# A change to a kernel

A Trainium2 kernel in Tile for eight cores. Each change is traced through the code before it is run; then its result is given, and at the end why.

## The inputs

From the reference program:

~~~python
kernel_name = 'mk_adj_ffn_d1_adj_r2_c0cf47'
_drawn_inputs = setup_float32
def setup_float32(seed: int=0):
    np.random.seed(seed)
    _w = jnp.asarray
    def _rec_inputs():
        import jax
        import jax.numpy as jnp
        _gk = jax.random.key(0)
        x = 7.22e-05 + 1 * jax.random.normal(jax.random.fold_in(_gk, 1), (64, 128, 512), jnp.float32)
        _a = jax.random.bernoulli(jax.random.fold_in(_gk, 2), 0.125, (64, 128, 128))
        _a = jnp.logical_or(_a, jnp.swapaxes(_a, -1, -2))
        _a = jnp.logical_or(_a, jnp.eye(128, dtype=bool))
        _af = _a.astype(jnp.float32)
        _af = _af * jax.random.uniform(jax.random.fold_in(_gk, 3), (64, 128, 128), jnp.float32, 0.05, 4.42607)
        adj = _af
        return (x, adj)
    x, adj = _rec_inputs()
    def _L0_gnn_setup():
        import jax, jax.numpy as jnp
        import numpy as np
        NUM_HEADS = 16
        key = jax.random.key(0)
        ks = jax.random.split(key, 7)
        B, N, D = (16, 256, 512)
        return {'x': jax.random.normal(ks[0], (B, N, D), dtype=jnp.float32), 'spatial_encoding': jax.random.normal(ks[1], (B, N, N), dtype=jnp.float32), 'edge_encoding': jax.random.normal(ks[2], (B, N, N), dtype=jnp.float32), 'Wq': jax.random.normal(ks[3], (D, D), dtype=jnp.float32) * D ** (-0.5), 'Wk': jax.random.normal(ks[4], (D, D), dtype=jnp.float32) * D ** (-0.5), 'Wv': jax.random.normal(ks[5], (D, D), dtype=jnp.float32) * D ** (-0.5), 'Wo': jax.random.normal(ks[6], (D, D), dtype=jnp.float32) * D ** (-0.5)}
    _L0_gnn_all = _L0_gnn_setup()
    _L0_gnn_in = {k: v for k, v in _L0_gnn_all.items() if k in ('Wq', 'Wk', 'Wv', 'Wo')}
    del _L0_gnn_all
    def _L0_ffn_setup():
        import jax, jax.numpy as jnp
        import numpy as np
        B, S, D, E, K = (4, 1024, 512, 8, 2)
        EPS, W_THRES, TEMP = (0.0001, 0.1, 1.0)
        key = jax.random.key(0)
        k1, k2, k3, k4, k5 = jax.random.split(key, 5)
        x = jax.random.normal(k1, (B, S, D), dtype=jnp.float32)
        gate_W = jax.random.normal(k2, (D, E), dtype=jnp.float32) * 0.02
        gate_b = jnp.zeros((E,), dtype=jnp.float32)
        expert_W = jax.random.normal(k3, (E, D, D), dtype=jnp.float32) * 0.02
        expert_b = jnp.zeros((E, D), dtype=jnp.float32)
        return {'x': x, 'gate_W': gate_W, 'gate_b': gate_b, 'expert_W': expert_W, 'expert_b': expert_b}
    _L0_ffn_all = _L0_ffn_setup()
    _L0_ffn_in = {k: v for k, v in _L0_ffn_all.items() if k in ('gate_W', 'gate_b', 'expert_W', 'expert_b')}
    del _L0_ffn_all
    return {'x': x, 'adj': adj, 'L0_gnn_Wq': _L0_gnn_in['Wq'], 'L0_gnn_Wk': _L0_gnn_in['Wk'], 'L0_gnn_Wv': _L0_gnn_in['Wv'], 'L0_gnn_Wo': _L0_gnn_in['Wo'], 'L0_ffn_gate_W': _L0_ffn_in['gate_W'], 'L0_ffn_gate_b': _L0_ffn_in['gate_b'], 'L0_ffn_expert_W': _L0_ffn_in['expert_W'], 'L0_ffn_expert_b': _L0_ffn_in['expert_b']}
def setup_float32(seed=0):
    import zlib
    import numpy as np
    out = dict(_drawn_inputs(seed))
    spreads = {'L0_ffn_gate_b': (0.0, 0.1), 'L0_ffn_expert_b': (0.0, 0.1)}
    factors = {}
    for name, (base, spread) in spreads.items():
        noise = np.random.default_rng([zlib.crc32(name.encode()), seed]).standard_normal(out[name].shape)
        drawn = base * np.exp(spread * noise) if base else spread * noise
        out[name] = jnp.asarray(drawn.astype(out[name].dtype))
    for name, factor in factors.items():
        out[name] = (out[name] * factor).astype(out[name].dtype)
    return out
def setup_inputs():
    return {k: jnp.asarray(v).astype(jnp.bfloat16) for k, v in setup_float32(0).items()}
~~~

## The kernel

This version passes the check below.

~~~python
import numpy as np
import ml_dtypes
from concourse import mybir
import concourse.bass as bass
from concourse.libnrt import (
    PhysicalAddress,
    get_dma_mask_from_physical,
    logical_to_physical_core_id,
)
BF = mybir.dt.bfloat16
F32 = mybir.dt.float32
U32 = mybir.dt.uint32
ALU = mybir.AluOpType
ACT = mybir.ActivationFunctionType
AX = mybir.AxisListType
ENG = mybir.EngineType
NB = 8
EPS = 1e-4
WTH = 0.1
def input_shard_spec():
    m = ("core_a", "core_b", "hbm")
    return {"x": (m, None, None), "adj": (m, None, None)}
def kernel(tc, ins, outs):
    nc = tc.nc
    out = outs[0]
    x, adj = ins["x"], ins["adj"]
    pid_sp = nc.sync.partition_id()
    is0 = pid_sp == 0
    bf = ml_dtypes.bfloat16
    ident_np = np.eye(128, dtype=np.float32).astype(bf)
    sel_np = np.zeros((128, 4, 128), np.float32)
    for i in range(4):
        for g in range(4):
            sel_np[32 * i + g, g, :] = 1.0
    blk_np = np.zeros((128, 32), np.float32)
    for p in range(128):
        blk_np[p, p % 32] = 2.0
    const_np = np.concatenate(
        [ident_np, blk_np.astype(bf), sel_np.reshape(128, 512).astype(bf)], axis=1
    )
    const_d = nc.inline_tensor(const_np)
    with (
        tc.tile_pool(name="cst", bufs=1) as cst,
        tc.tile_pool(name="sb", bufs=2) as sb,
        tc.tile_pool(name="small", bufs=2) as sm,
        tc.tile_pool(name="psS", bufs=1, space=bass.MemoryType.PSUM) as psS,
        tc.tile_pool(name="psM", bufs=1, space=bass.MemoryType.PSUM) as psM,
        tc.tile_pool(name="psF", bufs=1, space=bass.MemoryType.PSUM) as psF,
        tc.tile_pool(name="psT", bufs=1, space=bass.MemoryType.PSUM) as psT,
        tc.tile_pool(name="psO", bufs=1, space=bass.MemoryType.PSUM) as psO,
    ):
        const = cst.tile([128, 672], BF, name="const")
        xs = [cst.tile([128, 2, 512], BF, name=f"xs{p}") for p in range(4)]
        adjs = cst.tile([128, NB, 128], BF, name="adjs")
        adjR = [cst.tile([128, 4, 4, 128], BF, name=f"adjR{h}") for h in range(2)]
        adjT = [None] * NB
        wraw = [cst.tile([128, 4, 512], BF, name=f"wraw{i}") for i in range(3)]
        wraw.append(wraw[0])
        wT = [cst.tile([128, 4, 512], BF, name=f"wT{i}") for i in range(4)]
        ew = [cst.tile([128, 4, 512], BF, name=f"ew{e}") for e in range(8)]
        eb = cst.tile([8, 512], BF, name="eb")
        gw = cst.tile([128, 4, 8], BF, name="gw")
        gb = cst.tile([1, 8], BF, name="gb")
        ones1 = cst.tile([1, 128], BF, name="ones1")
        recv = cst.tile([128, NB, 7, 512], BF, name="recv")
        xnT = [cst.tile([128, 4, 256], BF, name=f"xnT{p}") for p in range(2)] * 2
        QT = [cst.tile([128, 4, 256], BF, name=f"QT{p}") for p in range(3)]
        KT = [cst.tile([128, 4, 256], BF, name=f"KT{p}") for p in range(3)]
        QT.append(QT[0])
        KT.append(KT[0])
        V = [cst.tile([128, 16, 33], BF, name=f"V{b}") for b in range(NB)]
        negm = [cst.tile([128, 4, 32], BF, name=f"negm{i}") for i in range(2)]
        iota8 = cst.tile([128, 8], F32, name="iota8")
        nhalf = cst.tile([128, 2], F32, name="nhalf")
        tph = psT.tile([128, 2, 512], BF, name="tph")
        ob = psO.tile([128, 512], F32, name="ob")
        tn = [0]
        def tp_tile():
            tn[0] += 1
            return tph[:, tn[0] % 2, :]
        ident = const[:, 0:128]
        blk = const[:, 128:160].unsqueeze(1).to_broadcast([128, 4, 32])
        sel = const[:, 160:672].rearrange("p (g m) -> p g m", g=4)
        W = [ins["L0_gnn_Wq"], ins["L0_gnn_Wk"], ins["L0_gnn_Wv"], ins["L0_gnn_Wo"]]
        xr = x.rearrange("(p b) n d -> p n b d", b=2)
        def wload(eng, i):
            eng.dma_start(wraw[i][:], W[i].rearrange("(c p) d -> p c d", p=128))
        nc.sync.dma_start(xs[0][:], xr[0])
        nc.scalar.dma_start(const[:], const_d[:, :])
        wload(nc.sync, 0)
        wload(nc.scalar, 1)
        nc.sync.dma_start(xs[1][:], xr[1])
        nc.sync.dma_start(adjs[:], adj.rearrange("b n m -> n b m"))
        wload(nc.sync, 2)
        nc.sync.dma_start(xs[2][:], xr[2])
        nc.sync.dma_start(xs[3][:], xr[3])
        nc.sync.dma_start(gw[:], ins["L0_ffn_gate_W"].rearrange("(c p) e -> p c e", p=128))
        nc.sync.dma_start(gb[:], ins["L0_ffn_gate_b"].rearrange("(o e) -> o e", o=1))
        nc.sync.dma_start(eb[:], ins["L0_ffn_expert_b"][:, :])
        for e in range(8):
            nc.sync.dma_start(
                ew[e][:], ins["L0_ffn_expert_W"][e].rearrange("(c p) f -> p c f", p=128)
            )
        nc.gpsimd.memset(nhalf[:], -0.5)
        for t in negm:
            nc.vector.memset(t[:], 0.0)
        for b in range(NB):
            nc.gpsimd.memset(V[b][:, :, 32:33], 1.0)
        nc.gpsimd.memset(ones1[:], 1.0)
        nc.gpsimd.iota(iota8[:], pattern=[[1, 8]], base=0, channel_multiplier=0,
                       allow_small_or_imprecise_dtypes=True)
        with tc.collective(
            replica_groups=[list(range(8))], shared_outs=[recv[:]], sems=NB
        ) as cc:
            def ln_stats(srcs, tag):
                n = len(srcs)
                mv = sm.tile([128, n, 2], F32, name="mv", tag="mv" + tag)
                rs = sm.tile([128, n], F32, name="rs", tag="rs" + tag)
                for q, src in enumerate(srcs):
                    st = sm.tile([128, 6], F32, name="bnst", tag="bnst" + tag)
                    nc.vector.bn_stats(st[:], src)
                    nc.vector.bn_aggr(mv[:, q, :], st[:])
                nc.gpsimd.tensor_scalar(rs[:], mv[:, :, 1], 1e-5, None, op0=ALU.add)
                nc.gpsimd.tensor_tensor(rs[:], rs[:], nhalf[:, 0:n], op=ALU.pow)
                return mv, rs
            def ln_apply(dst, src, mv, rs, q):
                nc.vector.tensor_scalar(
                    dst, src, mv[:, q, 0:1], rs[:, q:q + 1],
                    op0=ALU.subtract, op1=ALU.mult,
                )
            def transpose4(dst, src, eng=None):
                ps = tp_tile().rearrange("p (k n) -> p k n", k=4)
                for k in range(4):
                    nc.tensor.transpose(ps[:, k, :], src[:, k * 128:(k + 1) * 128], ident)
                nc.scalar.copy(dst, ps)
            wn = [0]
            def wtrans(i):
                for hf in range(2):
                    ps = psS.tile([128, 2, 512], BF, name="wtp", tag=f"S{wn[0] % 4}")
                    for kk in range(2):
                        kd = 2 * hf + kk
                        for c in range(4):
                            nc.tensor.transpose(
                                ps[:, kk, c * 128:(c + 1) * 128],
                                wraw[i][:, c, kd * 128:(kd + 1) * 128], ident,
                            )
                    if wn[0] % 2:
                        nc.vector.tensor_copy(wT[i][:, 2 * hf:2 * hf + 2, :], ps[:])
                    else:
                        nc.scalar.copy(wT[i][:, 2 * hf:2 * hf + 2, :], ps[:])
                    wn[0] += 1
            def ln1(p):
                mv, rs = ln_stats([xs[p][:, q, :] for q in range(2)], "a")
                xns = []
                for q in range(2):
                    xn = sb.tile([128, 512], BF, name="xn", tag="xn")
                    ln_apply(xn[:], xs[p][:, q, :], mv, rs, q)
                    xns.append(xn)
                return [
                    (lambda q=q: transpose4(xnT[p][:, :, q * 128:(q + 1) * 128], xns[q]))
                    for q in range(2)
                ]
            def mm_tile(tag=None):
                if tag is None:
                    return psM.tile([128, 512], F32, name="mm", tag="mm")
                return psS.tile([128, 512], F32, name="mms", tag=tag)
            def proj_qk(p, i, oo, tag=None, dve=False):
                ps = mm_tile(tag)
                for q in range(2):
                    o = 2 * oo + q
                    for k in range(4):
                        nc.tensor.matmul(
                            ps[:, q * 256:(q + 1) * 256],
                            wT[i][:, k, o * 128:(o + 1) * 128],
                            xnT[p][:, k, :], start=(k == 0), stop=(k == 3),
                        )
                d = (QT, KT)[i][p][:, 2 * oo:2 * oo + 2, :]
                pr = ps[:].rearrange("p (q t) -> p q t", q=2)
                if dve:
                    nc.vector.tensor_scalar(
                        d, pr, 512.0 ** -0.5 if i == 0 else 1.0, None, op0=ALU.mult)
                else:
                    nc.scalar.activation(
                        d, pr, ACT.Copy, scale=512.0 ** -0.5 if i == 0 else 1.0)
            def proj_v(b, tag=None):
                ps = mm_tile(tag)
                p, q = divmod(b, 2)
                for k in range(4):
                    nc.tensor.matmul(
                        ps[:], xnT[p][:, k, q * 128:(q + 1) * 128], wT[2][:, k, :],
                        start=(k == 0), stop=(k == 3),
                    )
                nc.scalar.copy(V[b][:, :, 0:32], ps[:].rearrange("p (h d) -> p h d", h=16))
            def proj(p):
                r = []
                for i in range(2):
                    for oo in range(2):
                        r.append(lambda i=i, oo=oo: proj_qk(p, i, oo))
                for q in range(2):
                    r.append(lambda q=q: proj_v(2 * p + q))
                return r
            def adj_t(b, tag=None):
                ps = mm_tile(tag)
                for j in range(4):
                    for i in range(4):
                        nc.tensor.matmul(
                            ps[32 * i:32 * i + 32, j * 128:(j + 1) * 128],
                            adjs[:, b, 32 * j:32 * j + 32], ident,
                            start=True, stop=True, tile_position=(0, 32 * i),
                            skip_group_check=True,
                        )
                adjT[b] = sb.tile([128, 4, 128], BF, name="adjT", tag="adjT", bufs=3)
                nc.scalar.copy(adjT[b][:].rearrange("p j n -> p (j n)"), ps[:])
            def adj_r(hf, j, tag=None):
                ps = mm_tile(tag)
                for i in range(4):
                    nc.tensor.matmul(
                        ps[32 * i:32 * i + 32, :], ident[:, 32 * j:32 * j + 32],
                        adjs[:, 4 * hf:4 * hf + 4, :].rearrange("p b m -> p (b m)"),
                        start=True, stop=True, tile_position=(0, 32 * i),
                        skip_group_check=True,
                    )
                nc.scalar.copy(adjR[hf][:, j].rearrange("p b m -> p (b m)"), ps[:])
            def score_mm(T, b, bias, lh, rh, nmT=None):
                p, q = divmod(b, 2)
                ts = slice(q * 128, (q + 1) * 128)
                for j in range(4):
                    for i in range(4):
                        r = slice(32 * i, 32 * i + 32)
                        nc.tensor.matmul(
                            T[i][:, :, 32 * j:32 * j + 32], bias[r, j, :], blk[r],
                            start=(j == 0), stop=True, tile_position=(32 * i, 0),
                            skip_group_check=(j > 0),
                        )
                for g in range(4):
                    for i in range(4):
                        r = slice(32 * i, 32 * i + 32)
                        nc.tensor.matmul(
                            T[i][:, g, :], lh[p][r, g, ts], rh[p][r, g, ts],
                            start=False, stop=True, tile_position=(32 * i, 0),
                            skip_group_check=True,
                        )
                if nmT is not None:
                    for g in range(4):
                        for i in range(4):
                            r = slice(32 * i, 32 * i + 32)
                            nc.tensor.matmul(
                                T[i][:, g, :], sel[r, g, :], nmT[r, :],
                                start=False, stop=True, tile_position=(32 * i, 0),
                                skip_group_check=True,
                            )
            def score_tiles(name):
                return [psS.tile([128, 4, 128], F32, name=f"{name}{i}", tag=f"S{i}")
                        for i in range(4)]
            def scores(b):
                S = score_tiles("S")
                score_mm(S, b, adjT[b], QT, KT)
                for i in range(4):
                    nc.vector.tensor_reduce(
                        negm[b % 2][:, i, 0:4], S[i][:], axis=AX.X, op=ALU.max, negate=True
                    )
            def max_t(b):
                ps = tp_tile()[:, 0:128]
                nc.tensor.transpose(
                    ps, negm[b % 2][:].rearrange("p a c -> p (a c)"), ident)
                nmT = sb.tile([128, 128], BF, name="nmT", tag="nmT")
                nc.scalar.copy(nmT[:], ps)
                return nmT
            def scores_t(b, nmT):
                ST = score_tiles("ST")
                score_mm(ST, b, adjR[b // 4][:, :, b % 4, :], KT, QT, nmT)
                PT = []
                for i in range(4):
                    t = sb.tile([128, 4, 128], BF, name="PT", tag=f"PT{i}")
                    nc.scalar.activation(t[:], ST[i][:], ACT.Exp)
                    PT.append(t)
                return PT
            def pv(b, PT, hf, oN):
                nm = negm[b % 2]
                o = ob[:, 0:264].rearrange("p (i g d) -> p i g d", i=2, g=4)
                for ii in range(2):
                    for g in range(4):
                        h = 4 * g + 2 * hf + ii
                        nc.tensor.matmul(
                            o[:, ii, g, :], PT[2 * hf + ii][:, g, :], V[b][:, h, :],
                            start=True, stop=True,
                        )
                rr = sm.tile([128, 2, 4], F32, name="rr", tag="rr")
                mk = sm.tile([128, 2, 4], F32, name="mk", tag="mk")
                nc.vector.reciprocal(rr[:], o[:, :, :, 32])
                nc.vector.scalar_tensor_tensor(
                    mk[:], o[:, :, :, 32], 128.0, nm[:, 2 * hf:2 * hf + 2, 0:4],
                    op0=ALU.not_equal, op1=ALU.logical_or,
                )
                nc.vector.tensor_tensor(rr[:], rr[:], mk[:], op=ALU.mult)
                nc.vector.tensor_tensor(
                    oN[:, :, 2 * hf:2 * hf + 2, :].rearrange("p g i d -> p i g d"),
                    o[:, :, :, 0:32],
                    rr[:].unsqueeze(3).to_broadcast([128, 2, 4, 32]), op=ALU.mult,
                )
            def out_proj(b, oT):
                ps = mm_tile()
                for k in range(4):
                    nc.tensor.matmul(ps[:], oT[:, k, :], wT[3][:, k, :],
                                     start=(k == 0), stop=(k == 3))
                x2 = sb.tile([128, 512], BF, name="x2", tag="x2")
                nc.vector.tensor_tensor(x2[:], ps[:], xs[b // 2][:, b % 2, :], op=ALU.add)
                mv, rs = ln_stats([x2[:]], "b")
                x2n = sb.tile([128, 512], BF, name="x2n", tag="x2n")
                ln_apply(x2n[:], x2[:], mv, rs, 0)
                return x2, x2n
            def gate_mm(x2T):
                gp = ob[:, 264:272]
                nc.tensor.matmul(gp, ones1[:], gb[:], start=True, stop=False)
                for k in range(4):
                    nc.tensor.matmul(gp, x2T[:, k, :], gw[:, k, :],
                                     start=False, stop=(k == 3))
                return gp
            def gate(gp):
                s = sm.tile([128, 8], F32, name="s", tag="s")
                nc.vector.tensor_scalar(s[:], gp, EPS, None, op0=ALU.max)
                t8 = sm.tile([128, 8], F32, name="t8", tag="t8")
                i8 = sm.tile([128, 8], U32, name="i8", tag="i8")
                nc.vector.max(t8[:], s[:])
                d8 = sm.tile([128, 8], F32, name="d8", tag="d8")
                nc.vector.tensor_scalar(d8[:], t8[:], t8[:, 0:1], None, op0=ALU.subtract)
                e8 = sm.tile([128, 8], F32, name="e8", tag="e8")
                es = sm.tile([128, 1], F32, name="es", tag="es")
                nc.scalar.activation(e8[:], d8[:], ACT.Exp, accum_out=es[:])
                nc.vector.max_index(i8[:], t8[:], s[:])
                oh = sm.tile([128, 2, 8], F32, name="oh", tag="oh")
                nc.vector.tensor_tensor(
                    oh[:], iota8[:].unsqueeze(1).to_broadcast([128, 2, 8]),
                    i8[:, 0:2].unsqueeze(2).to_broadcast([128, 2, 8]), op=ALU.is_equal)
                ri = sm.tile([128, 1], F32, name="ri", tag="ri")
                nc.vector.reciprocal(ri[:], es[:])
                w2 = sm.tile([128, 2], F32, name="w2", tag="w2")
                wt = sm.tile([128, 1], F32, name="wt", tag="wt")
                nc.vector.tensor_scalar(w2[:], e8[:, 0:2], ri[:], WTH, op0=ALU.mult, op1=ALU.max)
                nc.vector.scalar_tensor_tensor(
                    wt[:], w2[:, 0:1], w2[:, 1:2], w2[:, 0:1], op0=ALU.add, op1=ALU.bypass)
                rt = sm.tile([128, 1], F32, name="rt", tag="rt")
                nc.vector.reciprocal(rt[:], wt[:])
                nc.vector.tensor_scalar(w2[:], w2[:], rt[:], 0.5, op0=ALU.mult, op1=ALU.mult)
                c1 = sm.tile([128, 8], F32, name="c1", tag="c1")
                cb = sm.tile([128, 8], BF, name="cb", tag="cb")
                nc.vector.tensor_scalar(c1[:], oh[:, 0, :], w2[:, 0:1], None, op0=ALU.mult)
                nc.vector.scalar_tensor_tensor(
                    cb[:], oh[:, 1, :], w2[:, 1:2], c1[:], op0=ALU.mult, op1=ALU.add)
                return cb
            def comb_scale(cb, x2T):
                ct = tp_tile()[0:8, 0:128]
                nc.tensor.transpose(ct, cb[:], ident)
                cT = sb.tile([8, 128], BF, name="cT", tag="cT")
                nc.scalar.copy(cT[:], ct)
                xe = []
                for hf in range(2):
                    ps = mm_tile()
                    for q in range(4):
                        e = 4 * hf + q
                        nc.tensor.matmul(
                            ps[:, q * 128:(q + 1) * 128],
                            cb[:, e:e + 1].to_broadcast([128, 128]), ident,
                            start=True, stop=True)
                    cB = sb.tile([128, 4, 128], BF, name="cB", tag="cB")
                    nc.scalar.copy(cB[:].rearrange("p e n -> p (e n)"), ps[:])
                    t = sb.tile([128, 4, 4, 128], BF, name="xe", tag=f"xe{hf}")
                    nc.vector.tensor_tensor(
                        t[:], x2T[:].unsqueeze(1).to_broadcast([128, 4, 4, 128]),
                        cB[:].unsqueeze(2).to_broadcast([128, 4, 4, 128]), op=ALU.mult)
                    xe.append(t)
                return cT, xe
            def ffn(b, x2, cT, xe):
                st = {}
                def piece(e):
                    if e == 0:
                        st["ps"] = psF.tile([128, 512], F32, name="ff", tag="ff")
                        nc.tensor.matmul(st["ps"][:], cT[:], eb[:], start=True, stop=False)
                    ps = st["ps"]
                    for k in range(4):
                        nc.tensor.matmul(
                            ps[:], xe[e // 4][:, e % 4, k, :], ew[e][:, k, :],
                            start=False, stop=(e == 7 and k == 3))
                    if e == 7:
                        ot = sb.tile([128, 512], BF, name="ot", tag="ot")
                        nc.vector.tensor_tensor(ot[:], ps[:], x2[:], op=ALU.add)
                        nc.sync.dma_start(out[b], ot[:])
                        send(b, ot)
                return [lambda e=e: piece(e) for e in range(8)]
            def rank0_store(b):
                nc.sync.dma_start(
                    out.rearrange("(r b) n d -> n b r d", r=8)[:, b, 1:8, :],
                    recv[:, b], cond=is0, cond_hint=True,
                )
            def send(b, ot):
                for arm in tc.SwitchCoreId([ENG.Pool], n=256):
                    r = arm.logical % 8
                    base = arm.logical - r
                    node = arm.node_id_4 & 1
                    dst = logical_to_physical_core_id(base, node, trn_type="TRN2")
                    if r == 0:
                        if b > 0:
                            if b == 1:
                                cc.wait_entry_barrier(synchronizes=[recv[:]])
                            tot = 0
                            for q in range(1, 8):
                                src = logical_to_physical_core_id(
                                    base + q, node, trn_type="TRN2")
                                tot += bin(get_dma_mask_from_physical(src, dst)).count("1")
                            cc.wait_inc(cc.sems[b - 1], tot, acquire=[recv[:, b - 1]])
                    elif b < NB:
                        me = arm.pa.phys
                        pa = PhysicalAddress.from_phys(dst)
                        cc.remote_dma(
                            recv[:, b, r - 1, :], ot[:], remote_sem=cc.sems[b],
                            pid=pa.pnc, routing_id=pa.rid,
                            dma_engine_mask=get_dma_mask_from_physical(me, dst),
                        )
                if b > 0:
                    rank0_store(b - 1)
            fill = []
            def filler(n):
                for _ in range(n):
                    if fill:
                        fill.pop(0)()
            tr = ln1(0)
            wtrans(0)
            for f in tr:
                f()
            tr1 = ln1(1)
            proj_qk(0, 0, 0, "S2")
            proj_qk(0, 0, 1, "S3", dve=True)
            wtrans(1)
            proj_qk(0, 1, 0, "S0")
            proj_qk(0, 1, 1, "S1", dve=True)
            adj_t(0, "S2")
            fill += [lambda j=j: adj_r(0, j) for j in range(4)]
            wload(nc.sync, 3)
            wtrans(2)
            proj_v(0, "S0")
            proj_v(1, "S1")
            fill += [lambda: adj_t(1)] + tr1 + proj(1)
            prev = None
            for b in range(NB):
                scores(b)
                x2T = None
                if prev is not None:
                    x2T = sb.tile([128, 4, 128], BF, name="x2T", tag="x2T")
                    transpose4(x2T[:], prev[2])
                filler(4 if b == 0 else 2)
                if prev is not None:
                    gp = gate_mm(x2T)
                nmT = max_t(b)
                if prev is not None:
                    cb = gate(gp)
                filler(2)
                PT = scores_t(b, nmT)
                filler(2)
                oN = sb.tile([128, 4, 4, 32], BF, name="oN", tag="oN")
                pv(b, PT, 0, oN)
                if prev is not None:
                    cT, xe = comb_scale(cb, x2T)
                pv(b, PT, 1, oN)
                filler(2)
                oT = sb.tile([128, 4, 128], BF, name="oT", tag="oT")
                transpose4(oT[:], oN[:].rearrange("p g i d -> p (g i d)"))
                if prev is not None:
                    fill += ffn(b - 1, prev[1], cT, xe)
                if b == 0:
                    wtrans(3)
                filler(1)
                x2, x2n = out_proj(b, oT)
                if b in (0, 2):
                    p = b // 2 + 2
                    tr = ln1(p)
                    fill[:0] = tr + proj(p)
                if b < NB - 2:
                    fill.insert(0, lambda bb=b + 2: adj_t(bb))
                filler(2)
                if b in (0, 1, 3):
                    filler(max(0, len(fill) - (6 if b else 0)))
                if b == 2:
                    fill += [lambda j=j: adj_r(1, j) for j in range(4)]
                prev = (b, x2, x2n)
            x2T = sb.tile([128, 4, 128], BF, name="x2T", tag="x2T")
            filler(4)
            transpose4(x2T[:], prev[2])
            gp = gate_mm(x2T)
            filler(2)
            cb = gate(gp)
            filler(len(fill))
            cT, xe = comb_scale(cb, x2T)
            fill += ffn(NB - 1, prev[1], cT, xe)
            filler(8)
            send(NB, None)
~~~

## The check

Each version is built for the chip and then run in the instruction-level simulator with its race detector on. The run must end, and the outputs must be finite and agree with the reference within bounds. A version can fail by a data race, a semaphore race, a deadlock, NaN or inf, wrong values, a read of memory that it has not written, or a refusal by the build. The simulator fills memory that was never written with NaN and refuses most reads of bytes that still belong to an earlier tile. Tile gives a tile its slot at its first write; tiles of one tag take their slots in the order in which the code first writes them, while other ready work may be reordered; a deadlock over slots is found when the kernel is built. The race detector takes semaphore waits and drains, with what follows from them, as order. Queue order serves between TensorE's matmuls and transposes, except in the row-tile case below; on another engine it does not order a compute instruction's write after an earlier compute instruction's read, whatever the distance. It also counts as data races, when nothing orders them, two engines on one PSUM bank and 32-partition quadrant, reads included; two matmuls from different row tiles of one tiling mode into one bank and quadrant; and two Pool instructions in which different Q7 cores both read or both write the same 16 partitions, the cores being counted from each operand's start partition. A wait on an engine's compute instruction covers its earlier compute instructions. Most reads of SBUF or PSUM bytes last written under another tensor's name are refused, padding included.

## Change 1, to the kernel above

~~~diff
--- before.py
+++ after.py
@@ -15,6 +15,10 @@
 AX = mybir.AxisListType
 ENG = mybir.EngineType
 NB = 8
+NS = 6
+NT = NS * 2 + 7
+CAP = NS
+I32 = mybir.dt.int32
 EPS = 1e-4
 WTH = 0.1
 def input_shard_spec():
@@ -39,6 +43,20 @@
         [ident_np, blk_np.astype(bf), sel_np.reshape(128, 512).astype(bf)], axis=1
     )
     const_d = nc.inline_tensor(const_np)
+    tri_np = np.concatenate(
+        [np.triu(np.ones((128, 128), np.float32), 1), np.ones((128, 128), np.float32)], axis=1
+    ).astype(bf)
+    tri_d = nc.inline_tensor(tri_np)
+    tl = np.arange(NT, dtype=np.float32)
+    row = np.concatenate([
+        np.tile(128.0 * np.arange(CAP), 8),
+        np.repeat(tl, 8),
+        128.0 * CAP * np.arange(8),
+        tl,
+    ]).astype(np.float32)
+    cf_np = np.tile(row, (128, 1))
+    cf_d = nc.inline_tensor(cf_np)
+    NCF = row.shape[0]
     with (
         tc.tile_pool(name="cst", bufs=1) as cst,
         tc.tile_pool(name="sb", bufs=2) as sb,
@@ -57,12 +75,22 @@
         wraw = [cst.tile([128, 4, 512], BF, name=f"wraw{i}") for i in range(3)]
         wraw.append(wraw[0])
         wT = [cst.tile([128, 4, 512], BF, name=f"wT{i}") for i in range(4)]
-        ew = [cst.tile([128, 4, 512], BF, name=f"ew{e}") for e in range(8)]
+        ew = cst.tile([128, 4, 8 * 512], BF, name="ew")
+        tri = cst.tile([128, 256], BF, name="tri")
+        cf = cst.tile([128, NCF], F32, name="cf")
+        zero = cst.tile([128, 512], BF, name="zero")
+        cum = [cst.tile([128, 8], BF, name=f"cum{i}") for i in range(NS)]
+        ohk = cst.tile([128, NS, 2, 8], F32, name="ohk")
+        posk = cst.tile([128, NS, 2], F32, name="posk")
+        wk = cst.tile([128, NS, 2], F32, name="wk")
+        xb = [cst.tile([128, 512], F32, name=f"xb{i}") for i in range(NS)]
         eb = cst.tile([8, 512], BF, name="eb")
         gw = cst.tile([128, 4, 8], BF, name="gw")
         gb = cst.tile([1, 8], BF, name="gb")
         ones1 = cst.tile([1, 128], BF, name="ones1")
-        recv = cst.tile([128, NB, 7, 512], BF, name="recv")
+        recv = nc.dram_tensor("recv", [NB, 7, 128, 512], BF)
+        xd = nc.dram_tensor("xd", [8 * CAP * 128, 512], BF)
+        yd = nc.dram_tensor("yd", [NT * 128, 512], BF)
         xnT = [cst.tile([128, 4, 256], BF, name=f"xnT{p}") for p in range(2)] * 2
         QT = [cst.tile([128, 4, 256], BF, name=f"QT{p}") for p in range(3)]
         KT = [cst.tile([128, 4, 256], BF, name=f"KT{p}") for p in range(3)]
@@ -85,6 +113,7 @@
         xr = x.rearrange("(p b) n d -> p n b d", b=2)
         def wload(eng, i):
             eng.dma_start(wraw[i][:], W[i].rearrange("(c p) d -> p c d", p=128))
+        nc.gpsimd.memset(zero[:], 0.0)
         nc.sync.dma_start(xs[0][:], xr[0])
         nc.scalar.dma_start(const[:], const_d[:, :])
         wload(nc.sync, 0)
@@ -94,12 +123,20 @@
         wload(nc.sync, 2)
         nc.sync.dma_start(xs[2][:], xr[2])
         nc.sync.dma_start(xs[3][:], xr[3])
+        nc.sync.dma_start(tri[:], tri_d[:, :])
+        nc.sync.dma_start(cf[:], cf_d[:, :])
         nc.sync.dma_start(gw[:], ins["L0_ffn_gate_W"].rearrange("(c p) e -> p c e", p=128))
         nc.sync.dma_start(gb[:], ins["L0_ffn_gate_b"].rearrange("(o e) -> o e", o=1))
         nc.sync.dma_start(eb[:], ins["L0_ffn_expert_b"][:, :])
         for e in range(8):
             nc.sync.dma_start(
-                ew[e][:], ins["L0_ffn_expert_W"][e].rearrange("(c p) f -> p c f", p=128)
+                ew[:, :, e * 512:(e + 1) * 512],
+                ins["L0_ffn_expert_W"][e].rearrange("(c p) f -> p c f", p=128),
+            )
+        for e in range(8):
+            nc.sync.dma_start(
+                xd[e * CAP * 128:(e + 1) * CAP * 128, :].rearrange("(c p) d -> p c d", p=128),
+                zero[:].unsqueeze(1).to_broadcast([128, CAP, 512]),
             )
         nc.gpsimd.memset(nhalf[:], -0.5)
         for t in negm:
@@ -110,7 +147,7 @@
         nc.gpsimd.iota(iota8[:], pattern=[[1, 8]], base=0, channel_multiplier=0,
                        allow_small_or_imprecise_dtypes=True)
         with tc.collective(
-            replica_groups=[list(range(8))], shared_outs=[recv[:]], sems=NB
+            replica_groups=[list(range(8))], shared_outs=[recv[:, :, :, :]], sems=NB
         ) as cc:
             def ln_stats(srcs, tag):
                 n = len(srcs)
@@ -347,12 +384,158 @@
                 nc.vector.tensor_scalar(c1[:], oh[:, 0, :], w2[:, 0:1], None, op0=ALU.mult)
                 nc.vector.scalar_tensor_tensor(
                     cb[:], oh[:, 1, :], w2[:, 1:2], c1[:], op0=ALU.mult, op1=ALU.add)
-                return cb
-            def comb_scale(cb, x2T):
+                return cb, oh, w2
+            def comb_t(cb):
                 ct = tp_tile()[0:8, 0:128]
                 nc.tensor.transpose(ct, cb[:], ident)
                 cT = sb.tile([8, 128], BF, name="cT", tag="cT")
                 nc.scalar.copy(cT[:], ct)
+                return cT
+            thr = cf[:, 0:8 * CAP].rearrange("p (e t) -> p e t", e=8)
+            tcon = cf[:, 8 * CAP:8 * CAP + 8 * NT].rearrange("p (t e) -> p t e", e=8)
+            reg0 = cf[:, 8 * CAP + 8 * NT:8 * CAP + 8 * NT + 8]
+            tlin = cf[:, 8 * CAP + 8 * NT + 8:NCF]
+            scat = []
+            def route(b, oh, w2, x2n, x2, cT):
+                ohs = sm.tile([128, 8], BF, name="ohs", tag="ohs")
+                nc.vector.tensor_tensor(ohs[:], oh[:, 0, :], oh[:, 1, :], op=ALU.add)
+                nc.gpsimd.tensor_copy(ohk[:, b], oh[:])
+                nc.gpsimd.tensor_copy(wk[:, b], w2[:])
+                pp = ob[:, 272:280]
+                nc.tensor.matmul(pp, tri[:, 0:128], ohs[:], start=True, stop=(b == 0))
+                if b > 0:
+                    nc.tensor.matmul(pp, tri[:, 128:256], cum[b - 1][:], start=False, stop=True)
+                    nc.gpsimd.tensor_tensor(cum[b][:], cum[b - 1][:], ohs[:], op=ALU.add)
+                else:
+                    nc.gpsimd.tensor_copy(cum[b][:], ohs[:])
+                pf = sm.tile([128, 8], F32, name="pf", tag="pf")
+                nc.vector.tensor_tensor(pf[:], pp, reg0, op=ALU.add)
+                pm = sm.tile([128, 2, 8], F32, name="pm", tag="pm")
+                nc.vector.tensor_tensor(
+                    pm[:], oh[:], pf[:].unsqueeze(1).to_broadcast([128, 2, 8]), op=ALU.mult)
+                nc.vector.tensor_reduce(posk[:, b, :], pm[:], axis=AX.X, op=ALU.add)
+                ix = sm.tile([128, 2], U32, name="ix", tag="ix")
+                nc.vector.tensor_copy(ix[:], posk[:, b, :])
+                for j in range(2):
+                    i = nc.gpsimd.indirect_dma_start(
+                        out=xd[:, :],
+                        out_offset=bass.IndirectOffsetOnAxis(ap=ix[:, j:j + 1], axis=0),
+                        in_=x2n[:], in_offset=None,
+                    )
+                    for q in scat:
+                        tc.declare_no_dep(i.ins, q.ins, reason="distinct rows")
+                    scat.append(i)
+                ps = mm_tile()
+                nc.tensor.matmul(ps[:], cT[:], eb[:], start=True, stop=True)
+                nc.vector.tensor_tensor(xb[b][:], ps[:], x2[:], op=ALU.add)
+            def tile_map():
+                tot = ob[:, 280:288]
+                nc.tensor.matmul(tot, tri[:, 128:256], cum[NS - 1][:], start=True, stop=True)
+                tt = cst.tile([128, 8], F32, name="tt")
+                nc.vector.tensor_copy(tt[:], tot)
+                c1 = cst.tile([128, 8, CAP], F32, name="mc1")
+                nc.vector.tensor_tensor(
+                    c1[:], tt[:].unsqueeze(2).to_broadcast([128, 8, CAP]), thr, op=ALU.is_gt)
+                nt = cst.tile([128, 8], F32, name="nt")
+                nc.vector.tensor_reduce(nt[:], c1[:], axis=AX.X, op=ALU.add)
+                one8 = cst.tile([128, 8], F32, name="one8")
+                nc.vector.memset(one8[:], 1.0)
+                end = cst.tile([128, 8], F32, name="end")
+                nc.vector.tensor_tensor_scan(end[:], one8[:], nt[:], 0.0,
+                                             op0=ALU.mult, op1=ALU.add)
+                le = cst.tile([128, NT, 8], F32, name="le")
+                nc.vector.tensor_tensor(
+                    le[:], end[:].unsqueeze(1).to_broadcast([128, NT, 8]), tcon, op=ALU.is_le)
+                et = cst.tile([128, NT], F32, name="et")
+                nc.vector.tensor_reduce(et[:], le[:], axis=AX.X, op=ALU.add)
+                nc.vector.tensor_tensor(
+                    le[:], le[:], nt[:].unsqueeze(1).to_broadcast([128, NT, 8]), op=ALU.mult)
+                bt = cst.tile([128, NT], F32, name="bt")
+                nc.vector.tensor_reduce(bt[:], le[:], axis=AX.X, op=ALU.add)
+                nc.vector.tensor_scalar(et[:], et[:], 7.0, None, op0=ALU.min)
+                eo = cst.tile([128, NT], I32, name="eo")
+                nc.vector.tensor_scalar(eo[:], et[:], 512.0, None, op0=ALU.mult)
+                rw = cst.tile([128, NT], F32, name="rw")
+                nc.vector.tensor_tensor(rw[:], tlin, bt[:], op=ALU.subtract)
+                nc.vector.scalar_tensor_tensor(
+                    rw[:], et[:], float(CAP), rw[:], op0=ALU.mult, op1=ALU.add)
+                ro = cst.tile([128, NT], I32, name="ro")
+                nc.vector.tensor_scalar(ro[:], rw[:], 8.0 * CAP - 1, 128.0,
+                                        op0=ALU.min, op1=ALU.mult)
+                sh = cst.tile([128, 8], F32, name="sh")
+                nc.vector.tensor_tensor(sh[:], end[:], nt[:], op=ALU.subtract)
+                nc.vector.scalar_tensor_tensor(
+                    sh[:], sh[:], 128.0, reg0, op0=ALU.mult, op1=ALU.subtract)
+                pm = cst.tile([128, NS * 2, 8], F32, name="pmk")
+                nc.vector.tensor_tensor(
+                    pm[:], ohk[:].rearrange("p b j e -> p (b j) e"),
+                    sh[:].unsqueeze(1).to_broadcast([128, NS * 2, 8]), op=ALU.mult)
+                yp = cst.tile([128, NS * 2], F32, name="yp")
+                nc.vector.tensor_reduce(yp[:], pm[:], axis=AX.X, op=ALU.add)
+                yi = cst.tile([128, NS * 2], U32, name="yi")
+                nc.vector.tensor_tensor(
+                    yi[:], yp[:], posk[:].rearrange("p b j -> p (b j)"), op=ALU.add)
+                return eo, ro, yi
+            def tile_loads(ro):
+                xg = []
+                for t in range(NT):
+                    r = nc.sync.value_load(ro[0:1, t:t + 1], min_val=0,
+                                           max_val=(8 * CAP - 1) * 128)
+                    g = sb.tile([128, 512], BF, name="xg", tag="xg", bufs=NT)
+                    d = nc.sync.dma_start(g[:], xd[bass.ds(r, 128), :])
+                    for q in scat:
+                        tc.add_manual_dep(
+                            d.ins, q.ins.name,
+                            mybir.DependencyInfo(mybir.DependencyClass.Sync,
+                                                 mybir.DependencyReason.DATA),
+                            reason="rows placed")
+                    xg.append(g)
+                return xg
+            def tile_pieces(eo, xg):
+                xgT = {}
+                def tr(t):
+                    xgT[t] = sb.tile([128, 4, 128], BF, name="xgT", tag="xgT", bufs=3)
+                    transpose4(xgT[t][:], xg[t])
+                def mm(t):
+                    ev = nc.tensor.value_load(eo[0:1, t:t + 1], min_val=0, max_val=7 * 512)
+                    if t % 2:
+                        ps = psF.tile([128, 512], F32, name="ff", tag="ff")
+                    else:
+                        ps = mm_tile()
+                    for k in range(4):
+                        nc.tensor.matmul(ps[:], xgT[t][:, k, :], ew[:, k, bass.ds(ev, 512)],
+                                         start=(k == 0), stop=(k == 3))
+                    y = sb.tile([128, 512], BF, name="y", tag="y", bufs=4)
+                    if t % 2:
+                        nc.scalar.copy(y[:], ps[:])
+                    else:
+                        nc.vector.tensor_copy(y[:], ps[:])
+                    nc.sync.dma_start(yd[t * 128:(t + 1) * 128, :], y[:])
+                r = [lambda: tr(0)]
+                for t in range(NT):
+                    if t + 1 < NT:
+                        r.append(lambda t=t: (tr(t + 1), mm(t)))
+                    else:
+                        r.append(lambda t=t: mm(t))
+                return r
+            def collect(b, yi):
+                g = []
+                for j in range(2):
+                    t = sb.tile([128, 512], BF, name="yg", tag=f"yg{j}", bufs=3)
+                    nc.gpsimd.indirect_dma_start(
+                        out=t[:], out_offset=None, in_=yd[:, :],
+                        in_offset=bass.IndirectOffsetOnAxis(
+                            ap=yi[:, 2 * b + j:2 * b + j + 1], axis=0),
+                    )
+                    g.append(t)
+                nc.vector.scalar_tensor_tensor(
+                    xb[b][:], g[0][:], wk[:, b, 0:1], xb[b][:], op0=ALU.mult, op1=ALU.add)
+                ot = sb.tile([128, 512], BF, name="ot", tag="ot", bufs=4)
+                nc.vector.scalar_tensor_tensor(
+                    ot[:], g[1][:], wk[:, b, 1:2], xb[b][:], op0=ALU.mult, op1=ALU.add)
+                nc.sync.dma_start(out[b], ot[:])
+                send(b, ot)
+            def comb_scale(cb, x2T):
                 xe = []
                 for hf in range(2):
                     ps = mm_tile()
@@ -369,7 +552,7 @@
                         t[:], x2T[:].unsqueeze(1).to_broadcast([128, 4, 4, 128]),
                         cB[:].unsqueeze(2).to_broadcast([128, 4, 4, 128]), op=ALU.mult)
                     xe.append(t)
-                return cT, xe
+                return xe
             def ffn(b, x2, cT, xe):
                 st = {}
                 def piece(e):
@@ -379,18 +562,18 @@
                     ps = st["ps"]
                     for k in range(4):
                         nc.tensor.matmul(
-                            ps[:], xe[e // 4][:, e % 4, k, :], ew[e][:, k, :],
+                            ps[:], xe[e // 4][:, e % 4, k, :], ew[:, k, e * 512:(e + 1) * 512],
                             start=False, stop=(e == 7 and k == 3))
                     if e == 7:
-                        ot = sb.tile([128, 512], BF, name="ot", tag="ot")
+                        ot = sb.tile([128, 512], BF, name="ot", tag="ot", bufs=4)
                         nc.vector.tensor_tensor(ot[:], ps[:], x2[:], op=ALU.add)
                         nc.sync.dma_start(out[b], ot[:])
                         send(b, ot)
                 return [lambda e=e: piece(e) for e in range(8)]
             def rank0_store(b):
                 nc.sync.dma_start(
-                    out.rearrange("(r b) n d -> n b r d", r=8)[:, b, 1:8, :],
-                    recv[:, b], cond=is0, cond_hint=True,
+                    out.rearrange("(r b) n d -> b r n d", r=8)[b, 1:8],
+                    recv[b], cond=is0, cond_hint=True,
                 )
             def send(b, ot):
                 for arm in tc.SwitchCoreId([ENG.Pool], n=256):
@@ -401,18 +584,18 @@
                     if r == 0:
                         if b > 0:
                             if b == 1:
-                                cc.wait_entry_barrier(synchronizes=[recv[:]])
+                                cc.wait_entry_barrier(synchronizes=[recv[:, :, :, :]])
                             tot = 0
                             for q in range(1, 8):
                                 src = logical_to_physical_core_id(
                                     base + q, node, trn_type="TRN2")
                                 tot += bin(get_dma_mask_from_physical(src, dst)).count("1")
-                            cc.wait_inc(cc.sems[b - 1], tot, acquire=[recv[:, b - 1]])
+                            cc.wait_inc(cc.sems[b - 1], tot, acquire=[recv[b - 1]])
                     elif b < NB:
                         me = arm.pa.phys
                         pa = PhysicalAddress.from_phys(dst)
                         cc.remote_dma(
-                            recv[:, b, r - 1, :], ot[:], remote_sem=cc.sems[b],
+                            recv[b, r - 1], ot[:], remote_sem=cc.sems[b],
                             pid=pa.pnc, routing_id=pa.rid,
                             dma_engine_mask=get_dma_mask_from_physical(me, dst),
                         )
@@ -441,6 +624,19 @@
             proj_v(1, "S1")
             fill += [lambda: adj_t(1)] + tr1 + proj(1)
             prev = None
+            maps = []
+            def prep(prev, gp, x2T):
+                cb, oh, w2 = gate(gp)
+                cT = comb_t(cb)
+                if prev[0] < NS:
+                    route(prev[0], oh, w2, prev[2], prev[1], cT)
+                    if prev[0] == NS - 1:
+                        eo, ro, yi = tile_map()
+                        xg = tile_loads(ro)
+                        fill.extend(tile_pieces(eo, xg))
+                        fill.append(lambda: [collect(b, yi) for b in range(NS)])
+                    return None
+                return cb, cT
             for b in range(NB):
                 scores(b)
                 x2T = None
@@ -451,21 +647,22 @@
                 if prev is not None:
                     gp = gate_mm(x2T)
                 nmT = max_t(b)
+                pr = None
                 if prev is not None:
-                    cb = gate(gp)
+                    pr = prep(prev, gp, x2T)
                 filler(2)
                 PT = scores_t(b, nmT)
                 filler(2)
                 oN = sb.tile([128, 4, 4, 32], BF, name="oN", tag="oN")
                 pv(b, PT, 0, oN)
-                if prev is not None:
-                    cT, xe = comb_scale(cb, x2T)
+                if pr is not None:
+                    xe = comb_scale(pr[0], x2T)
                 pv(b, PT, 1, oN)
                 filler(2)
                 oT = sb.tile([128, 4, 128], BF, name="oT", tag="oT")
                 transpose4(oT[:], oN[:].rearrange("p g i d -> p (g i d)"))
-                if prev is not None:
-                    fill += ffn(b - 1, prev[1], cT, xe)
+                if pr is not None:
+                    fill += ffn(b - 1, prev[1], pr[1], xe)
                 if b == 0:
                     wtrans(3)
                 filler(1)
@@ -487,9 +684,9 @@
             transpose4(x2T[:], prev[2])
             gp = gate_mm(x2T)
             filler(2)
-            cb = gate(gp)
+            pr = prep(prev, gp, x2T)
             filler(len(fill))
-            cT, xe = comb_scale(cb, x2T)
-            fill += ffn(NB - 1, prev[1], cT, xe)
+            xe = comb_scale(pr[0], x2T)
+            fill += ffn(NB - 1, prev[1], pr[1], xe)
             filler(8)
             send(NB, None)
~~~

### Trace

1. Hunks in order.
 - Constants `NS=6`, `NT=19`, `CAP=6`, `I32`.
 - Inline tensors `tri_d` [128,256] and `cf_d` [128,227].
 - `ew` becomes one tile [128,4,4096]. New `cst` tiles are `tri, cf, zero, cum, ohk, posk, wk, xb`.
 - `recv` moves from SBUF to DRAM; `xd` [6144,512] and `yd` [2432,512] are DRAM.
 - Zero memset, loads, and eight zero fills of `xd`.
 - `gate` returns more; `comb_t` is split off.
 - `route`, `tile_map`, `tile_loads`, `tile_pieces` and `collect` are new. They use `ob` columns 272:288 and tags `mm`, `ff`, `xg`, `xgT`, `y`, `yg`; `ot` gets bufs=4.
 - `rank0_store` and `send` index the DRAM `recv`.
 - `prep` replaces the gate call; batches 0 to 5 go by routing, 6 and 7 by the old `ffn`.

2. Space. The old `recv` took 8*7*512*2 = 57344 bytes per partition. Additions: `xg` 19 KiB, `xb` 12, `yg` 6, `y` 4, `xgT` 3, `ot` 2, `zero` 1, then `tri`, `cf`, `le` and small tiles about 4. That is about 51 KiB against 56 freed. SBUF does not grow. No PSUM tile is added: `mm_tile()` and `ff` reuse tags, and `pp`/`tot` lie inside `ob`'s 512 columns.

3. Are the capacities sufficient? Six batches give 768 tokens, 1536 placements. One expert gets at most 768 rows if a token's two experts differ: exactly `CAP*128`. Tiles needed are at most 12 + 7 = 19 = `NT`. The counts hold.

4. Row positions. `triu(...,1)` gives tri[p,m]=1 for p<m, so `pp[m,e]` counts earlier tokens. For b>0 the ones block times `cum[b-1]` adds all earlier batches.
 - At b=0, `cum[0]` is a copy; at b=3, `cum[3]=cum[2]+ohs`; at b=5, `cum[5]` is complete. Values stay at 6 or below, exact in bf16, and PSUM sums in fp32.
 - `pf = pp + reg0` adds 768*e, and the sum over `oh*pf` selects one row per choice. `pp` is the only PSUM input. Rows lie in 0..6143.

5. Does `start=True` at column 272 break an open group in `ob`'s bank? PSUM page: `first_mm` clears the bits of the whole bank in the quadrants written. The gate group's five matmuls are consecutive and complete before `gate` reads `gp`; `ohs` derives from that read, so `pp` starts later. The second `pp` matmul directly follows the first, before `pv` writes. Same-bank TensorE writes of one tile keep queue order, and cross-engine accesses to it are serialised by Tile. `tot` is a single matmul. No partial sum is lost.

6. The tile map, by hand. `thr` is 128*t for t=0..5, so `nt` is ceil(count/128). The scan forms state*1 + nt, an inclusive sum. `et` counts experts with end <= t, and `bt` sums their `nt`, which is the start.
 - Take counts 200 and 100 first: nt=2,1, end=2,3. t=0 gives et=0, rw=0; t=2 gives et=1, rw=2-2+6=6, row 768. That is expert 1's region.
 - A tile past the last end has et=8, clamped to 7; rw = 42 + (t - total). With total 12 and t=18 this is 48, clamped to 47, row 6016, and 6016+128=6144. In bounds.
 - `eo` is at most 3584, and 3584+512=4096 fits `ew`.
 - `yi` is (end-nt)*128 - 768e + pos, which is start*128 plus the offset in the region. This matches where `mm(t)` stores.

7. Unwritten bytes. All of `xd` is zero filled: each expert covers `CAP*128` rows through `(c p) d`, so padding rows and idle tiles yield zero or real data, never NaN. `yd` gets all 19*128 rows. `ohk`, `wk` and `posk` are written for b=0..5 before `tile_map` at prev 5. `tri`, `cf` and `zero` are loaded or set under their own names. `xb[b]` is written in `route` before `collect`.

8. Can a scatter run before the zero fills, given `declare_no_dep` between scatters? That call removes only pairs with earlier scatters. The first scatter writes `xd[:, :]`, overlapping every fill, so Pool waits for the fills before issuing it; later scatters follow in the same Pool queue. Even if the history dropped the fills after the first scatter, Pool's wait has already passed.

9. Do scatters conflict with each other? They are unordered by design; the DMA page says DMAs on one queue are not ordered in completion. Safety rests on distinct rows. Between tokens, prefix positions in one region are distinct, since `ohs` counts both choices; across one token's two choices the regions differ; across batches `cum` offsets differ. The exception would be `max_index` returning one index twice for ties at `EPS`: both choices would then hit one row. The unchanged code also needs two distinct indices for its top-2 sum, though the printed lines do not show how ties resolve. A detector that judged the whole `xd[:, :]` footprint rather than touched rows would object; nothing printed says it does. A residual risk stays.

10. Reader order. Each `xg` load carries a Sync edge to every one of the 12 scatters in `scat`, so full completion precedes the load. The gather from `yd[:, :]` overlaps all 19 stores, so the ordinary dependency covers them. Nothing writes `xd` or `yd` later.

11. Did removing eight FFN pieces per batch leave a needed filler behind? After b=0 the queue is emptied. At b=1 only `adj_t(3)` enters and is popped. At b=2 nine items enter, two leave, then four `adj_r` join: 11. At b=3 nine leave before `out_proj`; `adj_t(5)` goes in front; two leave; `adj_r(1,3)` remains, since `len(fill) - 6` is negative. At b=4 the first `filler(2)` precedes `scores_t(4)`, which is the first reader of `adjR[1]`. It is popped in time. `proj(3)`, which overwrites the aliased `QT[0]`, still comes after batch 1.

12. Slots and send order. At b=6, 20 pieces plus `collect` enter `fill`; FFN pieces of batch 6 are appended at b=7, behind them. Sends go 0..5, 6, 7, then 8, on every core. `xg` has 19 slots for 19 tiles; `xgT` holds t and t+1 with 3; `y`, `yg` and `ot` rotate with readers already in the code. Rank 0's Pool wait for batch b-1 depends only on peers' sends, and peers do not wait for its stores. No cycle appears.

13. `recv` in DRAM. `recv[b, r-1]` is [128,512], as is `ot`. `rank0_store` maps [7,128,512] onto `out` rows r=1..7 in the same order, and `acquire=[recv[b - 1]]` covers it. The hangs page itself speaks of remote DMAs into HBM, so the destination is possible; how the collective resolves a DRAM address is not printed.

14. Operand legality. Pool ops touch SBUF only; cast copies to U32/I32 run on VectorE; reduces output fp32; index slices are [128,1]. Register-offset matmul operands and `value_load` on TensorE and SP hold up to 19 values each; the Trainium skill does not say how many registers exist. Numerically, `y` is rounded to bf16 before weighting, a small error; the bias goes through `cT`, and `w2` keeps the 0.5 factor.

15. Weighing: no certain fault is found. The riskiest access is the unordered pair of scatters into `xd`, closed by the distinct positions of `pf`. Remaining risk lies in how the race detector sees those scatters and in the build accepting the DRAM collective. The forecast is a pass.

Verdict before the run: it passes the check (chance of passing: 68 in 100).

### Result

The version passed the check.

## Why change 1 passed

A near version read memory that it had not written, or went out of bounds:

~~~text
concourse.bass_interp.WorkerFailure: Worker process crashed during simulation: 1 (exit code 1), 2 (exit code 1), 3 (exit code 1), 4 (exit code 1), 5 (exit code 1), 6 (exit code 1), 7 (exit code 1), 8 (exit code 1)
Worker 1 raised RuntimeError: Attempt to read data for sbuf tensor zero_141 (id: 24) accessed memory that's uninitialized
(The other workers' errors are in this exception's `raised`, and on stderr.)
~~~

From that version to this one:

~~~diff
--- before.py
+++ after.py
@@ -114,4 +114,5 @@
         def wload(eng, i):
             eng.dma_start(wraw[i][:], W[i].rearrange("(c p) d -> p c d", p=128))
+        nc.gpsimd.memset(zero[:], 0.0)
         nc.sync.dma_start(xs[0][:], xr[0])
         nc.scalar.dma_start(const[:], const_d[:, :])
@@ -139,5 +140,4 @@
             )
         nc.gpsimd.memset(nhalf[:], -0.5)
-        nc.gpsimd.memset(zero[:], 0.0)
         for t in negm:
             nc.vector.memset(t[:], 0.0)
~~~

The easiest place to break was the source of the eight `xd` fills. They read `zero[:].unsqueeze(1).to_broadcast([128, CAP, 512])`, so `zero` must be written earlier in the code.

This version puts `nc.gpsimd.memset(zero[:], 0.0)` before the first load. Tile therefore sees a write followed by reads and orders each fill after the memset. The near version had the same memset after `nc.gpsimd.memset(nhalf[:], -0.5)`, below the fills. Its run stopped with "sbuf tensor zero_141 ... accessed memory that's uninitialized". The message names the tensor but not the reading instruction; the eight fills are the only instructions in the code that read `zero`, so it is one of them. The rule comes from the code order and Tile's tracked dependencies: a later write cannot supply an earlier read, and Tile merely keeps it behind that read.

The remaining chain holds as well. Fills cover `8 * CAP * 128` = 6144 rows. The first scatter names all of `xd[:, :]`, and `declare_no_dep` drops only scatter-to-scatter pairs. Each tile load has a Sync edge to all 12 scatters. The largest row start, 6016, plus 128 ends at 6144.

The trace in hindsight. Step 7 touched the deciding place, yet its "`tri`, `cf` and `zero` are loaded or set under their own names" checked names and never compared the memset's position with the fills; the claim is true but incomplete.

Step 12 is false in "Rank 0's Pool wait for batch b-1": `cc.wait_inc` by default executes nothing and holds no engine. Later accesses to `recv[b - 1]`, here `rank0_store`, wait for the count. The absence of a cycle still stands.

Step 9 left the detector's view of the scatters open, and steps 13 and 14 left the DRAM collective and register use open. The pass settles these for this build and simulator; a chip was not run.

To carry over. When a change adds a constant tile that start-up DMAs read, check that its memset precedes those DMAs in code order, besides checking that it exists; Tile will not move a later write ahead of an earlier read.
